# A change to a kernel

A Trainium2 kernel in raw Bass. Each change is traced through the code before it is run; then its result is given, and at the end why.

## The inputs

From the reference program:

~~~python
kernel_name = 'mk_xattn_ffn_d2_seqx_r8_838e70'
~~~

The reference program's inputs, by name, type and shape:

~~~text
x: float32 [128, 64, 128]
ctx_1024: float32 [128, 64, 128]
L0_xattn_igate_w: float32 [8, 384]
L0_xattn_igate_b: float32 [8]
L0_xattn_fgate_w: float32 [8, 384]
L0_xattn_fgate_b: float32 [8]
L0_xattn_ln_scale: float32 [128]
L0_ffn_router_w: float32 [8, 128]
L0_ffn_experts_bias: float32 [8]
L0_ffn_w1: float32 [8, 128, 256]
L0_ffn_w3: float32 [8, 128, 256]
L0_ffn_w2: float32 [8, 256, 128]
L0_ffn_sw1: float32 [1, 128, 256]
L0_ffn_sw3: float32 [1, 128, 256]
L0_ffn_sw2: float32 [1, 256, 128]
L1_xattn_Wq: float32 [128, 128]
L1_xattn_bq: float32 [128]
L1_xattn_Wk: float32 [128, 128]
L1_xattn_bk: float32 [128]
L1_xattn_Wv: float32 [128, 128]
L1_xattn_bv: float32 [128]
L1_xattn_Wp: float32 [128, 128]
L1_xattn_bp: float32 [128]
L1_ffn_w1: float32 [8, 128, 352]
L1_ffn_w3: float32 [8, 128, 352]
L1_ffn_w2: float32 [8, 352, 128]
~~~

## The kernel

This version passes the check below. Parts that the changes do not touch are left out, as marked.

~~~python
from contextlib import ExitStack
import numpy as np
import concourse.bass as bass
from concourse import mybir
F32 = mybir.dt.float32
BF16 = mybir.dt.bfloat16
F16 = mybir.dt.float16
U32 = mybir.dt.uint32
ACT = mybir.ActivationFunctionType
ALU = mybir.AluOpType
AX = mybir.AxisListType
B, S, D = 128, 64, 128
TOKENS = B * S
P = 128
TILES = 4
GROUP = TILES * P
GB = GROUP // S
GROUPS = TOKENS // GROUP
# ... lines 19 to 26 left out
MASKED = -1.0e30
A_ROW = S
# ... lines 29 to 42 left out
ONE = 1
# ... lines 44 to 47 left out
C1 = S // E1
# ... lines 49 to 92 left out
class SplitWeights:
    def __init__(self, nc, ctx, sems):
# ... lines 95 to 98 left out
        self.hi, self.lo = ([self.table[:, :, 2 * w + part, :] for w in range(3)] for part in range(2))
# ... lines 100 to 103 left out
        self.half, self.minus_half = r.sb("half", [P, 1]), r.sb("minus_half", [P, 1])
# ... lines 105 to 122 left out
    def prepare_vector(self, v, ps):
# ... lines 124 to 137 left out
        v.tensor_scalar(self.half[:, :], self.y_unscale[:, :], 0.5, None, ALU.mult)
# ... lines 139 to 152 left out
    def prepare_scalar(self, act):
        act.wait_ge(self.step, ONE + 10)
        for w in range(3):
            act.activation(self.hi[w], by_unit(self.raw[w]), ACT.Identity, scale=self.scale_of(w)).then_inc(self.fed, 1)
# ... lines 157 to 159 left out
class HeadBuffers:
# ... lines 161 to 163 left out
    def clear(self, v, blank):
# ... lines 165 to 167 left out
        for k in range(3):
            for n in range(2):
                v.memset(self.vheads[k][n * S:(n + 1) * S, :, :, n, DH1:VW1], 1.0).then_inc(blank, 1)
class LayerNorm:
# ... lines 172 to 196 left out
    def root(self, pool, n, k):
# ... lines 198 to 200 left out
        pool.tensor_scalar(self.shifted[k][:, :], self.mv[k][:, :, 1], LN_EPS, None, ALU.add).then_inc(self.shifted_done, 1)
# ... lines 202 to 234 left out
class Early:
    def __init__(self, nc, ctx):
        buf = lambda name, shape: ctx.enter_context(nc.sbuf_tensor(f"early_{name}", shape, F32))
        self.xnT, self.ctxT = buf("xnT", [D, TOKENS]), buf("ctxT", [D, TOKENS])
        self.floor = buf("floor", [P, PAIRS, H0])
def phase_gates(nc, sems, a, s, res, early, split):
    with ExitStack() as ctx:
# ... lines 242 to 261 left out
        def _(sp):
# ... lines 263 to 270 left out
            for g in range(GROUPS):
                sp.dma_start(early.ctxT[:, tokens(g)], a["ctxT"][:, tokens(g)]).then_inc(ctx_in[g], 16)
# ... lines 273 to 281 left out
        def _(v):
# ... lines 283 to 291 left out
            v.tensor_tensor(wkv[:, :], wk[:, :], wv[:, :], ALU.add).then_inc(const_in, 1)
# ... lines 293 to 298 left out
        def _(pe):
# ... lines 300 to 308 left out
            for g in range(GROUPS):
# ... lines 310 to 312 left out
                pe.matmul(psG[g % 2][0:2 * H0, :], wkv[:, :], early.ctxT[:, tokens(g)], start=True, stop=False)
# ... lines 314 to 336 left out
def phase_decay(nc, sems, a, s, split, early):
    N = H0 * S
    with ExitStack() as ctx:
# ... lines 340 to 357 left out
        def _(sp):
# ... lines 359 to 364 left out
            for n in range(NSPLIT):
                sp.wait_ge(m_done, ONE + n + 1)
                for c in range(2):
                    sp.dma_start(s["m_rows"][2 * n + c].rearrange("(b m t) -> b m t", m=HP0, t=S),
# ... lines 369 to 371 left out
        def _(v):
# ... lines 373 to 376 left out
            v.tensor_scalar(t3[:, :], t2[:, :], 1.0, None, ALU.add).then_inc(dve_done, 1)
# ... lines 378 to 380 left out
            step(v.tensor_tensor_scan(cs[:, :], keep[:, :], logf[:, :], 0.0, ALU.mult, ALU.add))
            step(v.tensor_tensor(am[:, :], ig, cs[:, :], ALU.subtract))
            def part(whole, parts, n, done):
# ... lines 384 to 387 left out
            part(am, a_parts, 0, a_done)
            part(rest, a_parts, 1, a_done)
            part(rest, a_parts, 2, a_done)
            step(v.tensor_tensor_scan(peak[:, :], drop[:, :], am[:, :], 0.0, ALU.add, ALU.max))
# ... lines 392 to 394 left out
            part(neg_peak, m_parts, 0, m_done)
            part(rest, m_parts, 1, m_done)
            part(rest, m_parts, 2, m_done)
            split.prepare_vector(v, psW)
        @block.scalar
        def _(act):
            act.wait_ge(dve_done, ONE + 1)
            act.activation(t2[:, :], t1[:, :], ACT.Exp, scale=-1.0).then_inc(act_step, 1)
# ... lines 403 to 415 left out
        def _(pe):
            pe.wait_ge(const_in, ONE + 48)
            pe.wait_ge(dve_done, ONE + 3)
            for h in range(H0):
                for b2 in range(2):
                    ins = pe.matmul(psE[b2 * S:(b2 + 1) * S, h * PAIRS:(h + 1) * PAIRS], neg_max[:, h * S:(h + 1) * S],
                                    ident[:, b2::2], start=True, stop=True)
            ins.then_inc(turned, 1)
            split.prepare_tensor(pe, psW)
def phase_mlstm(nc, sems, a, s, early, res, front, cell):
    N = H0 * S
    with ExitStack() as ctx:
        r = Room(nc, ctx, sems, "mlstm")
        qmask = r.sb("qmask", [D, HP0])
        keys = [r.sb(f"keys{k}", [D, GB, 2, S]) for k in range(2)]
        queries = [r.sb(f"queries{k}", [D, GB, HP0, S]) for k in range(2)]
# ... lines 432 to 500 left out
        def _(pe):
            def scores(g, i):
# ... lines 503 to 508 left out
                for b2 in range(2):
                    b = 2 * i + b2
                    ins = pe.matmul(psS[c][:, b2 * HP0 * S:(b2 + 1) * HP0 * S], keys[g % 2][:, b, :, :].rearrange("p n t -> p (n t)"),
                                    queries[g % 2][:, b, :, :].rearrange("p m t -> p (m t)"), start=True, stop=True)
                ins.then_inc(qk_done, 1)
            def values(g, i):
# ... lines 515 to 520 left out
                for m in range(HP0):
                    for b2 in range(2):
                        at, col = (i % 2) * H0 * VW0 + 2 * m * VW0, (b2 * HP0 + m) * S
                        ins = pe.matmul(psV[g % 2][i // 2][b2 * S:(b2 + 1) * S, at:at + 2 * VW0], cT[c][:, col:col + S],
                                        vals[g % 2][:, (2 * i + b2) * HP0 + m, :, :].rearrange("p n w -> p (n w)"), start=True, stop=True)
# ... lines 526 to 541 left out
        def _(act):
            def spread_queries(g, part):
                if g >= 2:
                    act.wait_ge(qk_done, ONE + TILES * (g - 1))
                for m in part:
                    ins = act.activation(queries[g % 2][:, :, m, :], early.xnT[:, tokens(g)].rearrange("p (b t) -> p b t", b=GB),
                                         ACT.Identity, scale=qmask[:, m:m + 1])
                if part[-1] == HP0 - 1:
# ... lines 550 to 572 left out
        def _(v):
# ... lines 574 to 582 left out
            def divide(g):
# ... lines 584 to 596 left out
                steps(v.tensor_scalar(norm[:, :, :], norm[:, :, :], CELL_EPS, None, ALU.add))
# ... lines 598 to 619 left out
class Cell:
# ... lines 621 to 642 left out
    def apply(self, act, g):
# ... lines 644 to 648 left out
        for t in range(TILES):
            ins = act.activation(self.y[k][:, t, :], self.h[k][:, t, :], ACT.Identity, bias=self.start[k][:, t:t + 1],
                                 scale=self.ln.rstd[k][:, t:t + 1])
        ins.then_inc(self.y_done, 1)
    def finish(self, pool, g):
# ... lines 654 to 658 left out
        pool.tensor_tensor(x, x, y[:, :, :], ALU.add).then_inc(self.tail_done, 1)
# ... lines 660 to 671 left out
    def next_root(self, pool, n, first, last):
        cols = slice(first * TILES, last * TILES)
        pool.wait_ge(self.next_step, ONE + 2 * last)
        pool.tensor_scalar(self.shifted[:, cols], self.res.mv[:, cols, 1], LN_EPS, None, ALU.add).then_inc(self.root_step, 1)
# ... lines 676 to 685 left out
    def __init__(self, nc, ctx, sems, a, split):
        r = self.room = Room(nc, ctx, sems, "moe_in")
        self.ident = split.ident
        self.router, self.bias, self.iota = r.sb("router", [D, E0]), r.sb("bias", [P, E0]), r.sb("iota", [P, E0])
        self.earlier, self.every = r.sb("earlier", [P, P], BF16), r.sb("every", [P, P], BF16)
        self.region, self.region8 = r.sb("region", [P, TILES * E0]), r.sb("region8", [P, E0])
        self.steps512 = r.sb("steps512", [P, GROUPS])
        self.order, self.ones8 = r.sb("order", [P, SLOT_TILES]), r.sb("ones8", [P, E0])
        self.loaded = r.sem("loaded")
        self.consts = ((self.router, a["router"]), (self.bias, a["router_b"]), (self.iota, a["iota"]),
                       (self.earlier, a["earlier"].bitcast(BF16)), (self.every, a["every"].bitcast(BF16)),
                       (self.region, a["region"]), (self.region8, a["region8"]), (self.steps512, a["steps512"]),
                       (self.order, a["order"]), (self.ones8, a["ones8"]))
    def load(self, sp):
        for dst, src in self.consts:
            sp.dma_start(whole(dst), src).then_inc(self.loaded, 16)
class Routing:
    def __init__(self, nc, ctx):
        self.x = ctx.enter_context(nc.sbuf_tensor("res_x", [P, GROUPS * TILES, D], F32))
        self.row = ctx.enter_context(nc.sbuf_tensor("res_row", [P, GROUPS * TILES, 2], U32))
        self.slot = ctx.enter_context(nc.sbuf_tensor("res_slot", [P, GROUPS * TILES, 2], U32))
        self.cw = ctx.enter_context(nc.sbuf_tensor("res_cw", [P, GROUPS * TILES, 2], F32))
        self.mv = ctx.enter_context(nc.sbuf_tensor("res_mv", [P, GROUPS * TILES, 2], F32))
# ... lines 709 to 715 stand in the diff
        region, region8, steps512, order, ones8 = front.region, front.region8, front.steps512, front.order, front.ones8
        xn = cell.xn + [r.sb(f"xn{k}", [P, TILES, D]) for k in range(2, 4)]
        xnT = [r.sb(f"xnT{k}", [D, GROUP]) for k in range(2)]
        x_hi = [r.sb(f"x_hi{k}", [D, GROUP], F16) for k in range(2)]
        x_lo = [r.sb(f"x_lo{k}", [D, GROUP], F16) for k in range(2)]
        logits, top = r.sb("logits", [P, TILES, E0]), r.sb("top", [P, TILES, 8])
        where, wheref = r.sb("where", [P, TILES, 8], U32), r.sb("wheref", [P, TILES, 2])
        chosen = r.sb("chosen", [P, GROUPS * TILES, 2, E0])
        shift, moved = r.sb("shift", [P, E0]), r.sb("moved", [P, GROUPS * TILES, 2])
        either = [r.sb(f"either{k}", [P, TILES, E0], BF16) for k in range(2)]
        before_ = [r.sb(f"before{k}", [P, E0], BF16) for k in range(2)]
        both = r.sb("both", [P, E0])
        rank, picked = r.sb("rank", [P, TILES, E0]), r.sb("picked", [P, TILES, 2, E0])
        place = r.sb("place", [P, GROUPS * TILES, 2])
        gap, tanh = r.sb("gap", [P, GROUPS * TILES]), r.sb("tanh", [P, GROUPS * TILES])
        count = r.sb("count", [P, E0])
        tiles, ends = r.sb("tiles", [P, E0]), r.sb("ends", [P, E0])
        owner, begun = r.sb("owner", [P, SLOT_TILES]), r.sb("begun", [P, SLOT_TILES])
        offset, first_row = r.sb("offset", [P, SLOT_TILES]), r.sb("first_row", [P, SLOT_TILES])
        rows, owners = r.sb("rows", [P, SLOT_TILES], U32), r.sb("owners", [P, SLOT_TILES], U32)
        tails = r.sb("tails", [P, E0], U32)
        act_g = [r.sb(f"act_g{c}", [P, GROUP]) for c in range(CH0)]
        hid = [[r.sb(f"hid{u}{c}", [P, GROUP]) for c in range(CH0)] for u in range(2)]
        past, past_tiles = (hid[0][c][:, 0:SLOT_TILES * E0].rearrange("p (j e) -> p j e", e=E0) for c in range(2))
        full = past_tiles[:, 0:GROUPS, :].rearrange("p g e -> p e g")
        h_hi = [[r.sb(f"h_hi{u}{c}", [P, GROUP], F16) for c in range(CH0)] for u in range(3)]
        h_lo = [[r.sb(f"h_lo{u}{c}", [P, GROUP], F16) for c in range(CH0)] for u in range(3)]
        wt = [r.sb(f"wt{k}", [P, 6, HID0], F16) for k in range(NW)]
        xs = [*xn, cell.y[1], r.sb("xs5", [P, TILES, D])]
        y = [*cell.h, cell.y[0]]
        psT, psRK, psKV = r.ps("psT", [P, GROUP]), r.ps("psRK", [P, 512]), r.ps("psKV", [P, 512])
        psR, psK = psRK[:, 0:P], psRK[:, P:2 * P]
        psG = [r.ps(f"psG{c}", [P, GROUP]) for c in range(CH0)]
        psU = [r.ps(f"psU{c}", [P, GROUP]) for c in range(CH0)]
        psY = r.ps("psY", [P, TILES, D])
        w_done = r.sem("w")
        blank_done, tails_done, tails_in = r.sem("blank"), r.sem("tails"), r.sem("tails_in")
        xn_done, turned, x_hi_done, x_lo_done = r.sem("xn"), r.sem("turned"), r.sem("x_hi"), r.sem("x_lo")
        routed, either_done, counted, placed = r.sem("routed"), r.sem("either"), r.sem("counted"), r.sem("placed")
        scattered = [r.pool_dma_sem(f"scattered{q}") for q in range(4)]
        up_done, silu_done, h_done = r.sem("up"), r.sem("silu"), r.sem2("h")
        hi_done, lo_done, y_done, added = r.sem2("hi"), r.sem2("lo"), r.sem("y"), r.sem("added")
        front_step, gap_done, tanh_done, map_done = r.sem("front_step"), r.sem("gap"), r.sem("tanh"), r.sem("map")
        xs_in = [r.sem(f"xs_in{k}") for k in range(NB)]
        y_out = [r.sem(f"y_out{k}") for k in range(3)]
        k_full, k_raw, v_full, v_raw, v_moved = r.sem("k_full"), r.sem("k_raw"), r.sem("v_full"), r.sem("v_raw"), r.sem("v_moved")
# ... lines 762 to 774 stand in the diff
                sp.dma_start(s["xs"][bass.ds(tail, GROUP), :].rearrange("(p t) d -> p t d", p=P), y[0][:, :, :]).then_inc(tails_in, 16)
            sp.wait_ge(map_done, ONE + 1)
            sp.wait_ge(tails_in, ONE + 16 * (E0 + 1))
            for q in range(4):
                sp.wait_ge(scattered[q], 16 * 2 * TILES * (GROUPS // 4))
            def load(j):
                b, u = j % NB, GROUPS + j
                row = sp.value_load(rows[0:1, j:j + 1], min_val=0, max_val=E0 * REGION)
                if j >= NB:
                    sp.wait_ge(turned, ONE + u - NB + 1)
                sp.dma_start(xs[b][:, :, :], s["xs"][bass.ds(row, GROUP), :].rearrange(
                    "(p t) d -> p t d", p=P)).then_inc(xs_in[b], 16)
            def store(j):
                sp.wait_ge(added, ONE + GROUPS + j + 1)
                sp.dma_start(s["ys"][j * GROUP:(j + 1) * GROUP, :].rearrange("(p t) d -> p t d", p=P),
                             y[j % 3][:, :, :]).then_inc(y_out[j % 3], 16)
            for j in range(NB - 1):
                load(j)
            for j in range(SLOT_TILES):
# ... lines 794 to 801 stand in the diff
                pool.wait_ge(placed, ONE + g + 1)
                for t in range(TILES):
                    for n in range(2):
                        at = res.row[:, g * TILES + t, n:n + 1]
                        pool.indirect_dma_start(out=s["xs"], out_offset=bass.IndirectOffsetOnAxis(ap=at, axis=0),
                                                in_=xn[g % 4][:, t, :], in_offset=None).then_inc(scattered[g % 4], 16)
            def low_part(u):
                for c in range(CH0):
                    pool.wait_ge(hi_done[c], ONE + u + 1)
                    pool.tensor_tensor(h_lo[u % 3][c][:, :], hid[u % 2][c][:, :], h_hi[u % 3][c][:, :],
                                       ALU.subtract).then_inc(lo_done[c], 1)
            cell.begin(pool, GROUPS - 1)
            pool.memset(y[0][:, :, :], 0.0).then_inc(blank_done, 1)
            cell.finish(pool, GROUPS - 2)
            cell.finish(pool, GROUPS - 1)
            for g in range(GROUPS):
                scatter(g)
                if g == 0:
                    cell.next_root(pool, 6, GROUPS - 4, GROUPS)
            for u in range(GROUPS, UNITS):
                low_part(u)
        @block.tensor
        def _(pe):
            def turn(u):
# ... lines 826 to 828 left out
                else:
                    pe.wait_ge(xs_in[j % NB], ONE + 16 * (j // NB + 1))
                pe.wait_ge(x_lo_done, ONE + u)
                for t in range(TILES):
                    src = xn[u % 4] if j < 0 else xs[j % NB]
# ... lines 834 to 841 left out
            def count_(g):
                pe.wait_ge(either_done, ONE + g + 1)
                pe.wait_ge(placed, ONE + g)
                m = either[g % 2][:, :, :].rearrange("p t e -> p (t e)")
                pe.matmul(psK[:, 0:T4], earlier[:, :], m, start=True, stop=False)
                pe.matmul(psK[:, E0:T4], every[:, :], m[:, 0:T4 - E0], start=False, stop=False)
                pe.matmul(psK[:, 2 * E0:T4], every[:, :], m[:, 0:T4 - 2 * E0], start=False, stop=False)
                pe.matmul(psK[:, 3 * E0:T4], every[:, :], m[:, 0:T4 - 3 * E0], start=False, stop=False)
                pe.matmul(psK[:, 0:T4], every[:, :], before_[g % 2][:, :].unsqueeze(1).to_broadcast([P, TILES, E0]),
                          start=False, stop=True).then_inc(counted, 1)
            def project_k(g):
                pe.wait_ge(v_raw, ONE + g)
                pe.matmul(psKV[:, :], given.wk[:, :], given.ctxT[:, (g + 1) * GROUP:(g + 2) * GROUP], start=True, stop=True).then_inc(k_full, 1)
            def project_v(g):
                pe.wait_ge(k_raw, ONE + g + 1)
                for t in range(TILES):
                    at = (g + 1) * GROUP + t * P
                    ins = pe.matmul(psKV[:, t * P:(t + 1) * P], given.ctxT[:, at:at + P], given.wv[:, :], start=True, stop=True)
                ins.then_inc(v_full, 1)
# ... lines 861 to 864 left out
            def up_weights(u, w, part, c):
                cols = slice(c * P, (c + 1) * P)
                if u >= GROUPS:
                    return wt[(u - GROUPS) % NW][:, 2 * w + part, cols]
                return sw.table[:, E0, 2 * w + part, cols]
            def down_weights(u, part, c):
                if u >= GROUPS:
                    return wt[(u - GROUPS) % NW][:, 4 + part, c * D:(c + 1) * D]
                return sw.table[:, E0, 4 + part, c * D:(c + 1) * D]
# ... lines 874 to 877 left out
                for c in range(CH0):
                    pe.wait_ge(h_done[c], ONE + u)
                    for w, ps in enumerate((psG, psU)):
                        pe.matmul(ps[c][:, :], up_weights(u, w, 0, c), x_hi[u % 2][:, :], start=True, stop=False)
                        pe.matmul(ps[c][:, :], up_weights(u, w, 0, c), x_lo[u % 2][:, :], start=False, stop=False)
                        ins = pe.matmul(ps[c][:, :], up_weights(u, w, 1, c), x_hi[u % 2][:, :], start=False, stop=True)
                    ins.then_inc(up_done, 1)
            def down(u):
                for c in range(CH0):
                    pe.wait_ge(lo_done[c], ONE + u + 1)
                pe.wait_ge(added, ONE + u)
                for t in range(TILES):
                    cols = slice(t * P, (t + 1) * P)
                    for c in range(CH0):
                        hi, lo = h_hi[u % 3][c][:, cols], h_lo[u % 3][c][:, cols]
                        pe.matmul(psY[:, t, :], hi, down_weights(u, 0, c), start=(c == 0), stop=False)
                        pe.matmul(psY[:, t, :], hi, down_weights(u, 1, c), start=False, stop=False)
                        ins = pe.matmul(psY[:, t, :], lo, down_weights(u, 0, c), start=False, stop=(c == CH0 - 1))
                ins.then_inc(y_done, 1)
            pe.wait_ge(front.loaded, ONE + 16 * len(front.consts))
            turn(0)
            route(0)
            for g in range(GROUPS):
                if g + 1 < GROUPS:
                    turn(g + 1)
# ... lines 903 to 928 stand in the diff
            down(UNITS - 1)
        @block.scalar
        def _(act):
            def xT_out(u):
                act.wait_ge(turned, ONE + u + 1)
                if u < GROUPS:
                    if u >= 2:
                        act.wait_ge(routed, ONE + u - 1)
                    act.activation(xnT[u % 2][:, :], psT[:, :], ACT.Copy)
                if u >= 2:
                    act.wait_ge(up_done, ONE + CH0 * (u - 1))
                act.activation(x_hi[u % 2][:, :], psT[:, :], ACT.Copy, scale=X_SCALE).then_inc(x_hi_done, 1)
            def gate(u, c):
                act.wait_ge(up_done, ONE + CH0 * u + c + 1)
                act.wait_ge(h_done[c], ONE + u)
                act.activation(act_g[c][:, :], psG[c][:, :], ACT.Silu, scale=sw.unscale[:, 0:1]).then_inc(silu_done, 1)
            def high_part(u, c):
                act.wait_ge(h_done[c], ONE + u + 1)
                if u >= 3:
                    act.wait_ge(y_done, ONE + u - 2)
                act.activation(h_hi[u % 3][c][:, :], hid[u % 2][c][:, :], ACT.Copy).then_inc(hi_done[c], 1)
            def k_out(g):
# ... lines 951 to 964 stand in the diff
                if u + 1 < GROUPS:
                    xT_out(u + 1)
                if u > AHEAD:
                    v_out(u - 1 - AHEAD)
                gate(u, 0)
                if u:
                    high_part(u - 1, 1)
                gate(u, 1)
                high_part(u, 0)
                if u >= AHEAD:
# ... lines 975 to 985 stand in the diff
                    xT_out(u + 1)
                gate(u, 0)
                if u > GROUPS:
# ... lines 989 to 996 stand in the diff
            def normalise(g):
                if g >= 4:
                    v.wait_ge(scattered[g % 4], 16 * 2 * TILES * (g // 4))
                cell.next_apply(v, g, xn[g % 4]).then_inc(xn_done, 1)
            def low_x(u):
                v.wait_ge(x_hi_done, ONE + u + 1)
                v.scalar_tensor_tensor(out=x_lo[u % 2][:, :], in0=psT[:, :], scalar=X_SCALE, in1=x_hi[u % 2][:, :],
                                       op0=ALU.mult, op1=ALU.subtract).then_inc(x_lo_done, 1)
            def choose(g):
                k = g % 2
                v.wait_ge(routed, ONE + g + 1)
                step(v.tensor_tensor(logits[:, :, :], psR[:, 0:T4].rearrange("p (t e) -> p t e", t=TILES),
                                     bias[:, :].unsqueeze(1).to_broadcast([P, TILES, E0]), ALU.add))
                for t in range(TILES):
                    ins = v.max(top[:, t, :], logits[:, t, :])
                step(ins)
                v.tensor_tensor(gap[:, group(g)], top[:, :, 0], top[:, :, 1], ALU.subtract).then_inc(gap_done, 1)
                for t in range(TILES):
                    ins = v.max_index(where[:, t, :], top[:, t, :], logits[:, t, :])
                step(ins)
                step(v.tensor_copy(wheref[:, :, :], where[:, :, 0:2]))
                step(v.tensor_tensor(chosen[:, group(g), :, :], wheref[:, :, :].unsqueeze(3).to_broadcast([P, TILES, 2, E0]),
                                     iota[:, :].unsqueeze(1).unsqueeze(1).to_broadcast([P, TILES, 2, E0]), ALU.is_equal))
                if g >= 2:
                    v.wait_ge(counted, ONE + g - 1)
                v.tensor_tensor(either[k][:, :, :], chosen[:, group(g), 0, :], chosen[:, group(g), 1, :], ALU.add).then_inc(either_done, 1)
            def carry(g):
                k = g % 2
                v.wait_ge(either_done, ONE + g + 1)
                step(v.tensor_reduce(both[:, :], either[k][:, :, :].rearrange("p t e -> p e t"), AX.X, ALU.add))
                if g:
                    v.wait_ge(counted, ONE + g)
                return v.tensor_tensor(before_[1 - k][:, :], before_[k][:, :], both[:, :], ALU.add)
            def place_(g):
                k = g % 2
                v.wait_ge(counted, ONE + g + 1)
                step(v.tensor_tensor(rank[:, :, :], psK[:, 0:T4].rearrange("p (t e) -> p t e", t=TILES),
                                     region[:, :].rearrange("p (t e) -> p t e", t=TILES), ALU.add))
                step(v.tensor_tensor(picked[:, :, :, :], chosen[:, group(g), :, :],
                                     rank[:, :, :].unsqueeze(2).to_broadcast([P, TILES, 2, E0]), ALU.mult))
                step(v.tensor_reduce(place[:, group(g), :], picked[:, :, :, :], AX.X, ALU.add))
# ... lines 1038 to 1049 left out
            def add(g):
                v.wait_ge(y_done, ONE + g + 1)
                v.scalar_tensor_tensor(out=res.x[:, group(g), :], in0=psY[:, :, :], scalar=sw.y_unscale[:, 0:1],
                                       in1=res.x[:, group(g), :], op0=ALU.mult, op1=ALU.add).then_inc(added, 1)
# ... lines 1054 to 1057 left out
                    v.wait_ge(y_out[j % 3], ONE + 16 * (j // 3))
                v.tensor_scalar(y[j % 3][:, :, :], psY[:, :, :], sw.y_unscale[:, 0:1], None, ALU.mult).then_inc(added, 1)
            def weights_of(j):
                owner_of = v.value_load(owners[0:1, j:j + 1], min_val=0, max_val=E0)
                v.tensor_copy(wt[j % NW][:, :, :], sw.table[:, bass.ds(owner_of, 1), :, :].rearrange(
                    "p e w h -> p (e w) h")).then_inc(w_done, 1)
            def map_tiles():
                v.wait_ge(counted, ONE + GROUPS + 1)
                step(v.tensor_copy(count[:, :], psK[:, 0:E0]))
                v.tensor_tensor(tails[:, :], count[:, :], region8[:, :], ALU.add).then_inc(tails_done, 1)
                step(v.tensor_tensor(full[:, :, :], count[:, :].unsqueeze(2).to_broadcast([P, E0, GROUPS]),
                                     steps512[:, :].unsqueeze(1).to_broadcast([P, E0, GROUPS]), ALU.is_gt))
                step(v.tensor_reduce(tiles[:, :], full[:, :, :], AX.X, ALU.add))
                step(v.tensor_tensor_scan(ends[:, :], ones8[:, :], tiles[:, :], 0.0, ALU.mult, ALU.add))
                step(v.tensor_tensor(past[:, :, :], ends[:, :].unsqueeze(1).to_broadcast([P, SLOT_TILES, E0]),
                                     order[:, :].unsqueeze(2).to_broadcast([P, SLOT_TILES, E0]), ALU.is_le))
                step(v.tensor_reduce(owner[:, :], past[:, :, :], AX.X, ALU.add))
                step(v.tensor_tensor(past_tiles[:, :, :], past[:, :, :],
                                     tiles[:, :].unsqueeze(1).to_broadcast([P, SLOT_TILES, E0]), ALU.mult))
                step(v.tensor_reduce(begun[:, :], past_tiles[:, :, :], AX.X, ALU.add))
                step(v.tensor_tensor(offset[:, :], order[:, :], begun[:, :], ALU.subtract))
                step(v.tensor_scalar(offset[:, :], offset[:, :], float(GROUP), None, ALU.mult))
                step(v.scalar_tensor_tensor(out=first_row[:, :], in0=owner[:, :], scalar=float(REGION), in1=offset[:, :],
# ... lines 1081 to 1086 stand in the diff
                step(v.tensor_tensor(chosen[:, :, :, :].rearrange("p g n e -> p (g n) e"),
                                     chosen[:, :, :, :].rearrange("p g n e -> p (g n) e"),
                                     shift[:, :].unsqueeze(1).to_broadcast([P, GROUPS * TILES * 2, E0]), ALU.mult))
                step(v.tensor_reduce(moved[:, :, :], chosen[:, :, :, :], AX.X, ALU.add))
                step(v.tensor_tensor(res.slot[:, :, :], place[:, :, :], moved[:, :, :], ALU.add))
            def shares():
                v.wait_ge(tanh_done, ONE + 1)
                v.tensor_scalar(res.cw[:, :, 0], tanh[:, :], 0.5, 0.5, ALU.mult, ALU.add)
                step(v.tensor_scalar(res.cw[:, :, 1], tanh[:, :], -0.5, 0.5, ALU.mult, ALU.add))
            step(v.memset(before_[0][:, :], 0.0))
            cell.next_statistics(v, GROUPS - 3)
            low_x(0)
            v.wait_ge(front.loaded, ONE + 16 * len(front.consts))
            choose(0)
            for g in range(GROUPS):
                if g + 1 < GROUPS:
                    low_x(g + 1)
                gated(g, 0)
                gated(g, 1)
                if g < 2:
                    cell.next_statistics(v, GROUPS - 2 + g)
                if g + 2 < GROUPS:
                    normalise(g + 2)
                place_(g)
                ins = carry(g)
                if g + 1 < GROUPS:
                    step(ins)
                    choose(g + 1)
                else:
                    ins.then_inc(either_done, 1)
                low_part(g)
# ... lines 1118 to 1129 stand in the diff
                    low_x(u + 1)
                gated(u, 0)
                gated(u, 1)
                if u >= GROUPS + 2:
# ... lines 1134 to 1139 stand in the diff
class AttnInputs:
    def __init__(self, nc, ctx, sems, a, front):
        r = self.room = Room(nc, ctx, sems, "attn_in")
        self.ident, self.identb = front.ident, r.sb("identb", [P, P], BF16)
        self.wq, self.wk, self.wv, self.wp = (r.sb(n, [D, D]) for n in ("wq", "wk", "wv", "wp"))
        self.bq, self.bk, self.bvs, self.bp = r.sb("bq", [D, 1]), r.sb("bk", [D, 1]), r.sb("bvs", [D, P]), r.sb("bp", [P, D])
        self.qmask, self.kmask = r.sb("qmask", [D, 2]), r.sb("kmask", [D, 4])
        self.ctxT = r.sb("ctxT", [D, GROUP + TOKENS])
        self.loaded = r.sem("loaded")
        self.a = a
        self.consts = ((self.wq, a["wq"]), (self.wk, a["wk"]), (self.wv, a["wv"]), (self.wp, a["wp"]),
                       (self.bq, a["bq"]), (self.bk, a["bk"]), (self.bvs, a["bvs"]), (self.bp, a["bp"]),
                       (self.qmask, a["qmask"]), (self.kmask, a["kmask"]),
                       (self.identb, a["identb"].bitcast(BF16)))
        self.count = len(self.consts) + len(CTX_PARTS) - 1
    def load(self, sp):
        for dst, src in self.consts:
            sp.dma_start(whole(dst), src).then_inc(self.loaded, 16)
        for n in range(len(CTX_PARTS) - 1):
            first, last = CTX_PARTS[n] * GROUP, CTX_PARTS[n + 1] * GROUP
            sp.dma_start(self.ctxT[:, GROUP + first:GROUP + last], self.a["ctxT"][:, first:last]).then_inc(self.loaded, 16)
def phase_attention(nc, sems, a, s, hb, res, ffn, given, raw, sw, cell):
    HN, HM, HR = 2, 4, 2
    RH = D // HR
    with ExitStack() as ctx:
        r = Room(nc, ctx, sems, "attn")
        ident, identb, vraw = given.ident, given.identb, given.ctxT
        wq, wp, bq, bk, bvs, bp = given.wq, given.wp, given.bq, given.bk, given.bvs, given.bp
        qmask, kmask = given.qmask, given.kmask
# ... lines 1169 to 1171 left out
        QUARTER, KEYS = HR * HM * P, GB * HM * S
# ... lines 1173 to 1179 left out
        queries = [r.sb(f"queries{q}", [D, GB, HN, S]) for q in range(3)]
        last = 2 * QUARTER + 4 * GROUP
        keys = [spare[:, last:last + KEYS].rearrange("p (b m t) -> p b m t", b=GB, m=HM), *(r.sb(f"keys{q}", [D, GB, HM, S]) for q in range(1, 3))]
# ... lines 1183 to 1229 left out
        def _(pool):
# ... lines 1231 to 1238 left out
            def add_bias(g):
                pool.wait_ge(xn_done, ONE + g + 1)
                pool.tensor_tensor(res.x[:, group(g), :], res.x[:, group(g), :], bias[:, :].unsqueeze(1).to_broadcast([P, TILES, D]),
                                   ALU.add).then_inc(xb_done, 1)
# ... lines 1243 to 1267 left out
        def _(pe):
# ... lines 1269 to 1278 left out
            def plain(g, i):
# ... lines 1280 to 1285 left out
                for b2 in range(2):
                    b = 2 * i + b2
                    for rr in range(HR):
                        rows = slice(rr * RH, (rr + 1) * RH)
                        ins = pe.matmul(bank[:, rr * 512 + b2 * HM * S:rr * 512 + (b2 + 1) * HM * S],
# ... lines 1291 to 1297 left out
            def scores(g, i):
                pe.wait_ge(shift_done, ONE + g + 1)
                pe.wait_ge(prob_done, ONE + 4 * g + i)
                for b2 in range(2):
                    b = 2 * i + b2
                    for mp in range(HM // 2):
                        for rr in range(HR):
                            rows = slice(rr * RH, (rr + 1) * RH)
                            at = rr * 512 + (b2 * HM // 2 + mp) * P
                            pe.matmul(psT[:, at:at + P], keys[g % 3][rows, b, 2 * mp:2 * mp + 2, :].rearrange("p m t -> p (m t)"),
                                      queries[g % 3][rows, b, :, :].rearrange("p n t -> p (n t)"), start=True, stop=False)
                        for rr in range(HR):
                            rows = slice(rr * RH, (rr + 1) * RH)
                            at = rr * 512 + (b2 * HM // 2 + mp) * P
                            ins = pe.matmul(psT[:, at:at + P], sel[rows, b, mp, :], shift[rows, :], start=False, stop=True)
                ins.then_inc(scores_done, 1)
            def values(g, i):
# ... lines 1315 to 1319 left out
                for at in range(HP1):
                    rr, n, mp = at // 4, at // 2 % 2, at % 2
                    for b2 in range(2):
                        ins = pe.matmul(psO[i % 2][b2 * S:(b2 + 1) * S, at * 2 * VW1:(at + 1) * 2 * VW1],
                                        probT[i % 2][:, rr, b2, mp, n * S:(n + 1) * S],
                                        vheads[g % 3][:, 2 * i + b2, at, :, :].rearrange("p n w -> p (n w)"), start=True, stop=True)
# ... lines 1326 to 1382 left out
        def _(act):
            def tokens(g):
                return slice(g * GROUP, (g + 1) * GROUP)
            def k_out(g):
                if g >= 3:
                    act.wait_ge(scores_done, ONE + 4 * (g - 2))
                for m in range(HM):
                    ins = act.activation(keys[g % 3][:, :, m, :], raw[:, tokens(g)].rearrange("p (b t) -> p b t", b=GB), ACT.Identity,
                                         bias=kbias[:, m:m + 1], scale=kmask[:, m:m + 1])
                ins.then_inc(k_done, 1)
# ... lines 1393 to 1395 left out
            def q_out(g):
# ... lines 1397 to 1399 left out
                for n in range(HN):
                    ins = act.activation(queries[g % 3][:, :, n, :], psF[:, :].rearrange("p (b t) -> p b t", b=GB), ACT.Identity,
                                         bias=qbias[:, n:n + 1], scale=qmask[:, n:n + 1])
                ins.then_inc(q_done, 1)
            def v_out(g):
                if g >= 3:
                    act.wait_ge(values_done, ONE + 4 * (g - 2))
                for half in range(2):
                    rows = slice(half * S, (half + 1) * S)
                    ins = act.activation(vheads[g % 3][rows, :, :, half, 0:DH1],
                                         vraw[rows, tokens(g)].rearrange("p (b m w) -> p b m w", b=GB, m=HP1), ACT.Copy)
                ins.then_inc(v_done, 1)
# ... lines 1412 to 1421 left out
            for g in range(2):
                k_out(g)
            act.wait_ge(blank, ONE + 9)
            for g in range(2):
                v_out(g)
# ... lines 1427 to 1429 left out
            for g in range(LAST):
# ... lines 1431 to 1433 left out
                if two:
                    k_out(g + 2)
# ... lines 1436 to 1447 left out
                if two:
                    v_out(g + 2)
        @block.vector
        def _(v):
            def combine(g):
                x, pick = res.x[:, group(g), :], picks[g % 2]
                v.wait_ge(picks_in[g % 2], 16 * 2 * TILES * (g // 2 + 1))
                for t in range(TILES):
                    ins = v.scalar_tensor_tensor(out=x[:, t, :], in0=pick[0][:, t, :], scalar=res.cw[:, g * TILES + t, 0:1],
                                                 in1=x[:, t, :], op0=ALU.mult, op1=ALU.add)
                ins.then_inc(sum_step, 1)
                v.wait_ge(sum_step, ONE + g + 1)
                for t in range(TILES):
                    ins = v.scalar_tensor_tensor(out=x[:, t, :], in0=pick[1][:, t, :], scalar=res.cw[:, g * TILES + t, 1:2],
                                                 in1=x[:, t, :], op0=ALU.mult, op1=ALU.add)
# ... lines 1463 to 1475 left out
            def split_peak(g):
                v.wait_ge(peak_done, ONE + 4 * g + 4)
                v.wait_ge(turned, ONE + g)
                left = peak[:, :, :, :]
                v.tensor_scalar(parts[:, :, 0, :, :], left, -1.0, None, ALU.mult).then_inc(parts_step, 1)
                v.wait_ge(parts_step, ONE + g + 1)
                v.scalar_tensor_tensor(out=parts[:, :, 1, :, :], in0=left, scalar=-1.0, in1=parts[:, :, 0, :, :],
# ... lines 1483 to 1498 left out
            def out_(g):
# ... lines 1500 to 1503 left out
                v.tensor_tensor(out[g % 2][:, :, :], psB[:, :].rearrange("p (t d) -> p t d", t=TILES), res.x[:, group(g), :],
                                ALU.add).then_inc(out_done, 1)
# ... lines 1506 to 1510 left out
            v.tensor_tensor(bias[:, :], psB[:, 0:D], bp[:, :], ALU.add).then_inc(const_step, 1)
# ... lines 1512 to 1560 left out
FFN_ORDER = (0, 2, 1) + tuple(range(3, 2 * E1))
def unit_rows(dram, p, h):
    e, half = FFN_ORDER[p] // 2, FFN_ORDER[p] % 2
    rows = dram.rearrange("(b s) d -> b s d", s=S)
    return rows[half * S:(half + 1) * S, e * C1 + h * TILES:e * C1 + (h + 1) * TILES, :]
class Ffn:
# ... lines 1567 to 1583 left out
    def load(self, sp, s, p):
        for h in range(2):
            sp.dma_start(self.x[p % 4][h * S:(h + 1) * S, :, :], unit_rows(s["x3"], p, h)).then_inc(self.x_in[p % 4], 16)
# ... lines 1587 to 1598 left out
def phase_ffn(nc, sems, a, s, early, x3_stored, spare):
    UNITS = 2 * E1
    NC = len(CHUNKS1)
    with ExitStack() as ctx:
# ... lines 1603 to 1617 left out
        def _(sp):
            def store(p):
                sp.wait_ge(out_done, ONE + p + 1)
                for h in range(2):
                    sp.dma_start(unit_rows(s["out"], p, h), out[p % 2][h * S:(h + 1) * S, :, :]).then_inc(stored[p % 2], 16)
# ... lines 1623 to 1642 left out
        def _(pe):
# ... lines 1644 to 1656 left out
            def down(p):
                w = FFN_ORDER[p] // 2 % 3
                pe.wait_ge(h_done, ONE + NC * (p + 1))
                pe.wait_ge(out_done, ONE + p)
                for t in range(TILES):
                    for c, (f, m) in enumerate(CHUNKS1):
                        ins = pe.matmul(psY[:, t, :], hT[p % 2][c][0:m, t * P:(t + 1) * P], w2[w][0:m, c, :],
                                        start=(c == 0), stop=(c == NC - 1))
                ins.then_inc(y_done, 1)
            turn(0)
            for p in range(UNITS):
# ... lines 1668 to 1672 left out
                if p:
                    down(p - 1)
# ... lines 1675 to 1677 left out
            down(UNITS - 1)
# ... lines 1679 to 1699 left out
        def _(v):
# ... lines 1701 to 1706 left out
            def out_(p):
# ... lines 1708 to 1710 left out
                v.tensor_tensor(out[p % 2][:, :, :], psY[:, :, :], x[p % 4][:, :, :], ALU.add).then_inc(out_done, 1)
# ... lines 1712 to 1722 left out
SCRATCH = {
    "gates": ([B, 2 * H0, S], F32),
    "m_rows": ([NSPLIT * 2, B * HP0 * S], BF16),
# ... lines 1726 to 1730 left out
def build(nc, a, out):
# ... lines 1732 to 1734 left out
    with ExitStack() as shared:
# ... lines 1736 to 1748 left out
        given = AttnInputs(nc, shared, sems, a, front)
        raw = shared.enter_context(nc.sbuf_tensor("raw_keys", [D, TOKENS], F32))
        phase_moe(nc, sems, a, s, split, res, front, given, raw, cell)
        heads = HeadBuffers(nc, shared, sems)
        ffn = Ffn(nc, shared, sems, cell, front, raw)
        x3_stored = phase_attention(nc, sems, a, s, heads, res, ffn, given, raw, split, cell)
# ... lines 1755 to 1759 left out
def layouts(i):
# ... lines 1761 to 1766 left out
    values = ctx.reshape(B, S, HP0, 2, DH0).transpose(3, 1, 0, 2, 4)
    padded = np.zeros((2, S, B, HP0, 2, VW0), np.float32)
# ... lines 1769 to 1771 left out
    t = np.arange(S)
    pair_of = np.repeat(np.arange(2 * HP0), S)
    keys = np.zeros((DECAY_PAD, GROUP), np.float32)
    keys[0:S] = np.tile(np.eye(S), (1, 2 * TILES))
    keys[M_ROW:DECAY_ROWS] = np.tile(np.repeat(np.eye(2), S, 1), (NSPLIT, TILES))
    queries = np.zeros((DECAY_PAD, TILES, H0 * S), np.float32)
    queries[0:S] = np.where(t[:, None] <= np.tile(t, H0)[None], 0.0, MASKED)[:, None, :]
# ... lines 1779 to 1785 left out
    sel = ((of_b[:, None, None, None] == np.arange(GB)[None, :, None, None]) &
           (of_m[:, None, None, None] == (2 * np.arange(2)[:, None] + np.arange(P)[None] // S)[None, None]))
    f2 = np.zeros((E1, len(CHUNKS1) * P, D), np.float32)
    f2[:, 0:FF1] = i["L1_ffn_w2"]
    return {
        "x": i["x"].reshape(TOKENS, D),
        "ctxT": ctx.T,
        "values": padded.reshape(P, B * HP0, 2, VW0), "keys0": np.where(odd, ctx.T.reshape(D, B, 1, S), np.float32(0)),
# ... lines 1794 to 1823 left out
def kernel(**inputs):
# ... lines 1825 to 1834 left out
    return got.reshape(B, S, D)
~~~

## The check

Each version is built for the chip and then run in the instruction-level simulator with its race detector on. The run must end, and the outputs must be finite and agree with the reference within bounds. A version can fail by a data race, a semaphore race, a deadlock, NaN or inf, wrong values, a read of memory that it has not written, or a refusal by the build. The simulator fills memory that was never written with NaN and refuses most reads of bytes that still belong to an earlier tile. The race detector takes semaphore waits and drains, with what follows from them, as order. Queue order serves between TensorE's matmuls and transposes, except in the row-tile case below; on another engine it does not order a compute instruction's write after an earlier compute instruction's read, whatever the distance. It also counts as data races, when nothing orders them, two engines on one PSUM bank and 32-partition quadrant, reads included; two matmuls from different row tiles of one tiling mode into one bank and quadrant; and two Pool instructions in which different Q7 cores both read or both write the same 16 partitions, the cores being counted from each operand's start partition. A wait on an engine's compute instruction covers its earlier compute instructions. Most reads of SBUF or PSUM bytes last written under another tensor's name are refused, padding included.

## Change 1, to the kernel above

~~~diff
--- before.py
+++ after.py
@@ -709,7 +709,7 @@
 def phase_moe(nc, sems, a, s, sw, res, front, given, raw, cell):
     T4 = TILES * E0
     UNITS = GROUPS + SLOT_TILES
-    NB, NW, AHEAD = 6, 4, 4
+    NB, NW, AHEAD = 6, 4, 2
     with ExitStack() as ctx:
         r = Room(nc, ctx, sems, "moe")
         ident, router, bias, iota, earlier, every = front.ident, front.router, front.bias, front.iota, front.earlier, front.every
@@ -762,13 +762,25 @@
         block = ctx.enter_context(nc.Block())
         def group(g):
             return slice(g * TILES, (g + 1) * TILES)
+        LATE = GROUPS + 3 * AHEAD + 2
+        def left_at(u):
+            return GROUPS - AHEAD + (u - GROUPS - 1) // 2 if u > GROUPS else GROUPS, (u - GROUPS - 1) % 2
         @block.sync
         def _(sp):
             r.start_at_one(sp)
+            def move_values(g):
+                sp.wait_ge(v_raw, ONE + g + 1)
+                sp.wait_ge(v_moved, ONE + 16 * 4 * g)
+                staged, final = (given.ctxT[:, n * GROUP:(n + 1) * GROUP].rearrange("p (t n c) -> p t n c", t=TILES, n=2) for n in (g + 1, g))
+                for b2 in range(2):
+                    for half in range(2):
+                        sp.dma_start(final[half * S:(half + 1) * S, :, b2, :], staged[b2 * S:(b2 + 1) * S, :, half, :]).then_inc(v_moved, 16)
             given.room.start_at_one(sp)
             given.load(sp)
             sp.wait_ge(blank_done, ONE + 1)
             sp.dma_start(s["xs"][E0 * REGION:SLOT_ROWS, :].rearrange("(p t) d -> p t d", p=P), y[0][:, :, :]).then_inc(tails_in, 16)
+            for g in range(GROUPS - AHEAD - 1):
+                move_values(g)
             sp.wait_ge(tails_done, ONE + 1)
             for e in range(E0):
                 tail = sp.value_load(tails[0:1, e:e + 1], min_val=0, max_val=E0 * REGION - GROUP)
@@ -794,8 +806,11 @@
                 if j + NB - 1 < SLOT_TILES:
                     load(j + NB - 1)
                 store(j)
+                if j <= 2 * AHEAD and j % 2 == 0:
+                    move_values(GROUPS - AHEAD - 1 + j // 2)
             for b in range(3):
                 sp.wait_ge(y_out[b], ONE + 16 * len(range(b, SLOT_TILES, 3)))
+            sp.wait_ge(v_moved, ONE + 16 * 4 * GROUPS)
         @block.gpsimd
         def _(pool):
             def scatter(g):
@@ -903,26 +918,26 @@
                 up(g)
                 if g + 1 < GROUPS:
                     route(g + 1)
+                count_(g)
                 if g == AHEAD:
                     pe.wait_ge(given.loaded, ONE + 16 * given.count)
                 if g >= AHEAD:
                     project_k(g - AHEAD)
                 if g >= 2:
                     down(g - 2)
-                count_(g)
                 if g >= AHEAD:
                     project_v(g - AHEAD)
             total()
-            for g in range(GROUPS - AHEAD, GROUPS):
-                project_k(g)
-                if g >= GROUPS - 2:
-                    down(g)
-                project_v(g)
+            down(GROUPS - 2)
+            down(GROUPS - 1)
             turn(GROUPS)
             for u in range(GROUPS, UNITS):
                 if u + 1 < UNITS:
                     turn(u + 1)
                 up(u)
+                left, part = left_at(u)
+                if left < GROUPS:
+                    (project_v if part else project_k)(left)
                 if u >= GROUPS + 2:
                     down(u - 2)
             down(UNITS - 2)
@@ -951,14 +966,8 @@
                 act.wait_ge(k_full, ONE + g + 1)
                 act.activation(raw[:, g * GROUP:(g + 1) * GROUP], psKV[:, :], ACT.Copy).then_inc(k_raw, 1)
             def v_out(g):
-                staged, final = (given.ctxT[:, n * GROUP:(n + 1) * GROUP].rearrange("p (t n c) -> p t n c", t=TILES, n=2) for n in (g + 1, g))
                 act.wait_ge(v_full, ONE + g + 1)
                 act.activation(given.ctxT[:, (g + 1) * GROUP:(g + 2) * GROUP], psKV[:, :], ACT.Copy).then_inc(v_raw, 1)
-                act.wait_ge(v_raw, ONE + g + 1)
-                act.wait_ge(v_moved, ONE + 16 * 4 * g)
-                for b2 in range(2):
-                    for half in range(2):
-                        act.dma_start(final[half * S:(half + 1) * S, :, b2, :], staged[b2 * S:(b2 + 1) * S, :, half, :]).then_inc(v_moved, 16)
             xT_out(0)
             cell.apply(act, GROUPS - 1)
             for u in range(GROUPS):
@@ -975,11 +984,6 @@
                     k_out(u - AHEAD)
             v_out(GROUPS - 1 - AHEAD)
             high_part(GROUPS - 1, 1)
-            for g in range(GROUPS - AHEAD, GROUPS):
-                k_out(g)
-                v_out(g)
-            act.wait_ge(gap_done, ONE + GROUPS)
-            act.activation(tanh[:, :], gap[:, :], ACT.Tanh, scale=0.5).then_inc(tanh_done, 1)
             xT_out(GROUPS)
             for u in range(GROUPS, UNITS):
                 if u + 1 < UNITS:
@@ -989,8 +993,13 @@
                     high_part(u - 1, 1)
                 gate(u, 1)
                 high_part(u, 0)
+                left, part = left_at(u)
+                if left < GROUPS:
+                    (v_out if part else k_out)(left)
+                if u == LATE:
+                    act.wait_ge(gap_done, ONE + GROUPS)
+                    act.activation(tanh[:, :], gap[:, :], ACT.Tanh, scale=0.5).then_inc(tanh_done, 1)
             high_part(UNITS - 1, 1)
-            act.wait_ge(v_moved, ONE + 16 * 4 * GROUPS)
         @block.vector
         def _(v):
             step = Steps(v, front_step)
@@ -1081,6 +1090,7 @@
                                             op0=ALU.mult, op1=ALU.add))
                 v.tensor_copy(owners[:, :], owner[:, :])
                 v.tensor_scalar(rows[:, :], first_row[:, :], float(E0 * REGION), None, ALU.min).then_inc(map_done, 1)
+            def find_slots():
                 step(v.tensor_tensor(shift[:, :], ends[:, :], tiles[:, :], ALU.subtract))
                 step(v.scalar_tensor_tensor(out=shift[:, :], in0=shift[:, :], scalar=float(GROUP), in1=region8[:, :],
                                             op0=ALU.mult, op1=ALU.subtract))
@@ -1118,12 +1128,11 @@
                 if g >= 2:
                     add(g - 2)
             map_tiles()
-            add(GROUPS - 2)
-            add(GROUPS - 1)
-            shares()
             v.wait_ge(map_done, ONE + 1)
             weights_of(0)
             weights_of(1)
+            add(GROUPS - 2)
+            add(GROUPS - 1)
             low_x(GROUPS)
             for u in range(GROUPS, UNITS):
                 if u + 1 < UNITS:
@@ -1134,6 +1143,10 @@
                     y_out_(u - 2)
                 if u + 2 < UNITS:
                     weights_of(u + 2 - GROUPS)
+                if u == LATE:
+                    shares()
+                if u == LATE + 3:
+                    find_slots()
             y_out_(UNITS - 2)
             y_out_(UNITS - 1)
 CTX_PARTS = (0, 2, 6, 11, GROUPS)
~~~

### Trace

1. The hunks, in order.
- `NB, NW, AHEAD = 6, 4, 2`: AHEAD goes from 4 to 2, which shifts every K/V projection index.
- New `LATE = GROUPS + 3 * AHEAD + 2` and `left_at(u)`. GROUPS is 8192/512 = 16, so LATE is 24.
- SP gains `move_values(g)`: it waits on `v_raw` and `v_moved` and issues four DMAs inside `given.ctxT`. It is called 13 times before the tails, then at j = 0, 2, 4, with a closing `v_moved` wait.
- TensorE: `count_(g)` moves ahead of `project_k` and `down`. The trailing projections move to units 17 to 20 (bank psKV).
- ScalarE: `v_out` loses its `v_raw` and `v_moved` waits and its DMAs, the trailing loop goes, and the Tanh moves to u = 24.
- VectorE: `find_slots` is split out of `map_tiles` and called at u = 27. `shares` moves to u = 24. `weights_of(0)` and `weights_of(1)` now precede `add(14)` and `add(15)`.

2. Is every group projected exactly once? In the main loop `project_k(g - AHEAD)` runs for g = 2..15, covering 0..13, and `project_v` likewise. `left_at` parses as a pair whose first member is conditional. u = 16 gives 16 (skipped); 17 gives (14, 0); 18 gives (14, 1); 19 gives (15, 0); 20 gives (15, 1); 21 gives 16 (skipped). ScalarE matches: `k_out(u - 2)` for 0..13; `v_out(u - 3)` for u = 3..15 gives 0..12; `v_out(13)` follows the loop; 14 and 15 come from `left_at`. SP: `range(13)` moves 0..12, and `GROUPS - AHEAD - 1 + j // 2` at j = 0, 2, 4 gives 13, 14, 15. Sixteen moves of 64 meet the final `ONE + 16 * 4 * GROUPS`.

3. Is psKV handed over safely? `project_k(g)` waits `v_raw >= ONE + g`, so `v_out(g-1)` has finished reading. `project_v(g)` waits `k_raw >= ONE + g + 1`. `k_out` and `v_out` wait `k_full` and `v_full`. TensorE and ScalarE alternate on the bank by semaphores alone.

4. ctxT hazards with the DMAs on SP. Move g reads column group g+1 and writes column group g. The read follows `sp.wait_ge(v_raw, ONE + g + 1)`. Group g was last read by move g-1, covered in full by `v_moved >= ONE + 64 * g`. TensorE's read of group g for `project_v(g-1)` precedes `v_full`, then `v_out(g-1)`, then `v_raw`.

Does `v_out(g)` on ScalarE now race a move, its `v_moved` wait being gone? It writes group g+1. Moves up to g-1 touch groups up to g only, and move g waits for this write. The input load of those columns is ordered by `pe.wait_ge(given.loaded, ...)` at g = 2, before the first projection. The waits removed from ScalarE guarded only those DMAs. Its other writes keep their own waits: `h_done` for act_g, `up_done` for x_hi, `y_done` for h_hi, `routed` for xnT. The DMA page's warning about DMAs in flight on one semaphore does not bite, because each wait asks for the total of every DMA issued so far.

5. Can SP now hold up the front loop? It blocks until `v_raw` reaches ONE + 13, from `v_out(12)` at ScalarE u = 15. `given.load` and the blank DMA were already issued. The next SP work waits `tails_done`, which VectorE gives in `map_tiles` after its loop. Nothing in the printed loop waits on an SP action in between.

6. `count_(g)` earlier: is there a deadlock? It waits `either_done >= ONE + g + 1` and `placed >= ONE + g`, both from VectorE trip g-1. That trip needs `up(g-1)`, `route(g)` and `count_(g-1)`, and its `add(g-3)`, issued after `choose(g)`, needs `down(g-3)` from TensorE trip g-1. VectorE trip g-2 ends with `add(g-4)`, needing `down(g-4)`. None needs TensorE past `route(g+1)` in trip g.

At g = 5: `project_k(3)` waits `v_out(2)`, which ScalarE does in u = 5 after `xT_out(6)`, fed by `turn(6)`. `project_v(3)` waits `k_out(3)`, after `high_part(5, 0)`, which needs `y_done >= ONE + 3`, that is `down(2)` in trip 4. No cycle.

7. Does `count_(g)` collide on bank psRK? VectorE's possible earlier reads are `choose(g)` on psR, done before `either_done`, and `place_(g-1)` on psK, done by `placed`. Its read of `route(g+1)`'s result is in `choose(g+1)`, after `place_(g)` has waited `counted`. `before_[g % 2]` comes from `carry(g-1)`, stepped before `choose(g)`. The body of `route` is left out, but its position relative to `count_` is unchanged.

8. The seam at unit 16. TensorE runs `total`, `down(14)`, `down(15)`, `turn(16)`. `down(15)` needs `low_part(15)`, hence `high_part(15, 1)`, which follows `v_out(13)`; `project_v(13)` is issued in trip 15. It also needs `added >= ONE + 15`, that is `add(14)`, which now follows `map_tiles` and two `weights_of`. `map_tiles` needs only `total`. `weights_of` reads owners behind `v.wait_ge(map_done, ONE + 1)` and fills fresh wt slots. The chain goes forward.

9. `past` and `past_tiles` are hid[0]. With `find_slots` gone from the middle, does `gated(16)` overwrite them too soon? Their last readers, the multiply and the `begun` reduce, are wrapped in `step`, with further steps after them. The body of `Steps` is left out, but `choose` relies on each step having finished before the next line. `find_slots` itself reads ends, tiles, region8, chosen and place; none is in hid or rewritten after the front loop in the printed lines.

10. Late units. u = 17: `project_k(14)` waits `v_out(13)`. u = 18: `project_v(14)` waits `k_out(14)` at the end of ScalarE's 17, which needs `y_done >= ONE + 15`, met. u = 19: `project_k(15)` waits `v_out(14)` at the end of ScalarE's 18, needing `down(15)` and `gated(18, 0)`; VectorE reaches that gate without `down(17)`. u = 20: `project_v(15)` waits `k_out(15)`, needing `down(16)`, issued at 18. All are met by earlier issues.

SP at j = 2 waits `v_out(14)`, with loads up to j = 7 already issued. At j = 4 it waits `v_out(15)` (u = 20), with loads up to 9 issued. Stores come before the moves, so `y_out` for the next y reuse is not blocked by a cycle.

11. u = 24: VectorE's `shares` waits `tanh_done`. ScalarE's Tanh follows `high_part(24, 0)`, needing `gated(24, 0)`, issued before `shares`, and `down(21)`, issued at 23. `gap_done` has 16 increments by then. res.cw and res.slot (u = 27) are read only in the attention phase. SLOT_TILES is left out, but 16384 routed rows in tiles of 512 need at least 32 units, so 24 and 27 are reached.

12. No new buffer appears, and every moved operand keeps its engine except the DMAs, which go from ScalarE to SP with the same access patterns. The riskiest new access is move g writing columns that were staged a moment before, now detached from ScalarE's queue; `sp.wait_ge(v_moved, ONE + 16 * 4 * g)` together with the `v_raw` wait closes it. No fault was found, so a pass is forecast, the remaining doubt lying in the lines left out.

Verdict before the run: it passes the check (chance of passing: 90 in 100).

### Result

The version passed the check. It also gave the right result on a Trainium2 chip.

## Why change 1 passed

A near version failed with a data race:

~~~text
PsumBankConflict: PSUM bank conflict (core 0): DVE READ(moe_psRK) and the earlier PE WRITE(moe_psRK) both use PSUM bank 1, partitions 0-31, and nothing orders them: the earlier instruction is PE instruction #852 and engine DVE is only synchronized with PE instructions through #848.
Prior Instruction I-5245 :  PE Matmult out=[dt.float32@moe_psRK_set+24:[[512, 128], [1, 8]]] in=[dt.float32@moe_in_router_set:[[8, 128], [1, 8]], dt.float32@moe_xnT1_set+384:[[512, 128], [1, 128]]] start_tensor_calc=True stop_tensor_calc=True tile_size=(128, 128) tile_position=(0, 0)  update:S[moe_routed]++1
[cut]
~~~

From that version to this one:

~~~diff
--- before.py
+++ after.py
@@ -917,7 +917,7 @@
                     turn(g + 1)
                 up(g)
-                count_(g)
                 if g + 1 < GROUPS:
                     route(g + 1)
+                count_(g)
                 if g == AHEAD:
                     pe.wait_ge(given.loaded, ONE + 16 * given.count)
~~~

The tightest place is bank `psRK`, which holds both `psR` and `psK`. `place_(g)` reads `psK` after `v.wait_ge(counted, ONE + g + 1)`, and `route(g + 1)` writes `psR` in the same bank. The version issues `route(g + 1)` before `count_(g)`, whose last matmul increments `counted`. The rule in the check, that a wait on an engine's compute instruction covers its earlier compute instructions, therefore makes that one wait cover the route matmuls as well.

The near version had `count_(g)` first, so `route(g + 1)` came after the increment. Its message shows this: PE #852 writes `moe_psRK` from `moe_in_router` and `moe_xnT1` at +384 and updates `moe_routed`, while DVE is synchronized only through #848. The four instructions #849 to #852 fit the four router matmuls of one group, so #848 is likely the last `count_` matmul and the DVE read likely the `psK` read in `place_`. Disjoint columns do not help: the PSUM page has a TensorE write and a VectorE read collide on a shared bank and quadrant, which makes the hazard real on the chip, though the near version there is not run.

The DMAs moved from ScalarE to SP hold by `v_raw` and by `v_moved` waits for full totals.

The trace in hindsight. The forecast was right. Step 7 met the deciding bank and noted that route's position relative to `count_` "is unchanged", which is what the near version altered. It listed `choose(g)` and `place_(g-1)` as earlier reads and `choose(g+1)` as a later one, and did not say that `place_(g)` reads the bank `route(g + 1)` writes, nor that `counted` covers route because it is issued earlier. Step 12 ranked the ctxT moves above this. Steps 7 and 9 leaned on the left-out bodies of `route` and `Steps`. The pass settles for the simulator the doubts on psKV, the moves and the late units.

To carry over. When a matmul group is moved past another that shares its PSUM bank, check for each reader whether the waits its engine has passed cover every matmul into that bank that is not itself held back until after the read, not only those whose columns it reads.
